# A change to a kernel

A Trainium2 kernel in raw Bass. Each change is traced through the code before it is run; then its result is given, and at the end why.

## The inputs

From the reference program:

~~~python
kernel_name = 'mk_adj_preln_d2_adj_r2_79a6ce'
~~~

The reference program's inputs, by name, type and shape:

~~~text
x: float32 [4096, 128]
adj: float32 [4096, 4096]
L0_gnn_W0: float32 [128, 128]
L0_gnn_b0: float32 [128]
L0_gnn_W1: float32 [128, 128]
L0_gnn_b1: float32 [128]
L1_gnn_W: float32 [128, 128]
L1_gnn_b: float32 [128]
~~~

## The kernel

This version passes the check below. Parts that the changes do not touch are left out, as marked.

~~~python
from contextlib import ExitStack
import concourse.bass as bass
from concourse import mybir
ALU = mybir.AluOpType
ACT = mybir.ActivationFunctionType
AX_X = mybir.AxisListType.X
F32 = mybir.dt.float32
F32R = mybir.dt.float32r
U8 = mybir.dt.uint8
U16 = mybir.dt.uint16
I32 = mybir.dt.int32
P = 128
EPS_LN = 1e-5
TINY = 2.0 ** -100
SAFE_SCORE = 60.0
def build(nc, x, adj, W0, b0, W1, b1, Wg, bg, out):
    N, E = x.shape
    assert E == P
    BW = 512
    NB = N // BW
    NJ = N // P
    RT = BW // P
    UNITS = NJ // 2
    CC = 1024
    NC = N // CC
    LOADS = NJ * NC
    CHUNKS, NATS, LEAD = 3, 2, 6
    SCALE = float(E) ** -0.5
    SLOTS = 4
    W = E + 1
# ... lines 31 to 34 left out
    hiT_dram = nc.dram_tensor("hiT_scratch", [P, N], F32, kind="Internal").ap()
    loT_dram = nc.dram_tensor("loT_scratch", [P, N], F32, kind="Internal").ap()
    x1_dram = nc.dram_tensor("x1_scratch", [P, NJ, P], F32, kind="Internal").ap()
    with ExitStack() as ctx:
        base = -(-nc.sbuf_base // 32) * 32
        at = {"next": base}
        SIZE = {F32: 4, F32R: 4, U8: 1, U16: 2, I32: 4}
# ... lines 42 to 66 left out
        minus_half, _, _ = place("minus_half", [P, NJ], F32)
# ... lines 68 to 102 left out
        x_in, _, _ = place("x_in", [P, NJ, P], F32, offset=adjT_at + 7 * blk)
        h_in, _, _ = place("h_in", [P, NJ, P], F32, offset=adjT_at + 6 * blk)
# ... lines 105 to 110 left out
        x_mv, _, o = place("x_mv", [P, NJ, 2], F32, offset=o)
        x_var, _, o = place("x_var", [P, NJ], F32, offset=o)
        x_rstd, _, o = place("x_rstd", [P, NJ], F32, offset=o)
# ... lines 114 to 120 left out
        def bank(name, shape):
            return ctx.enter_context(nc.psum_tensor(name, shape, F32))
        pS = bank("pS", [P, 2, 2, BW])
        pAcc = bank("pAcc", [P, 2, BW])
        pTurn = bank("pTurn", [P, BW])
        pMisc = bank("pMisc", [P, BW])
        def sem(name):
            return ctx.enter_context(nc.semaphore(name))
        def each(name, count):
            return [sem(f"{name}{k}") for k in range(count)]
        x_loaded, w_loaded, bias_loaded, col0_loaded = each("x_loaded", NJ // RT), sem("w_loaded"), sem("bias_loaded"), sem("col0_loaded")
        zeroed, consts_ready, node_ready = sem("zeroed"), sem("consts_ready"), sem("node_ready")
        x_stats_made, x_means_made, x_var_ready = sem("x_stats_made"), sem("x_means_made"), sem("x_var_ready")
        x_rstd_ready, h_ready = sem("x_rstd_ready"), sem("h_ready")
        w_turned, w_high_ready, w_low_ready = sem("w_turned"), sem("w_high_ready"), sem("w_low_ready")
        h_turned, high_ready, low_ready = sem("h_turned"), sem("high_ready"), sem("low_ready")
        col0_step, col0_counted, col0_total, nf_ready, rows_ready = (sem("col0_step"), sem("col0_counted"), sem("col0_total"),
                                                                     sem("nf_ready"), sem("rows_ready"))
        feat_made, feat_ready, feat_totalled = each("feat_made", 2), each("feat_ready", 2), each("feat_totalled", 2)
# ... lines 140 to 143 left out
        acc_kept, epi_step = each("acc_kept", 2), each("epi_step", 2)
        h1_turned, h1_high, h1_low, h1_stored = sem("h1_turned"), sem("h1_high"), sem("h1_low"), sem("h1_stored")
# ... lines 146 to 156 left out
        wide_by_dve, wide_by_act, adj_used = sem("wide_by_dve"), sem("wide_by_act"), sem("adj_used")
        agg_kept, res_made, res_ready, res_stored = sem("agg_kept"), sem("res_made"), sem("res_ready"), each("res_stored", 2)
        GROUPS = NJ // RT
        EPI = (7, 5)
        KEEP, PROJECT, FINISH = 11, 16, 22
        PROJECT_FIRST, FINISH_FIRST = 4, 9
        def wait(eng, s, value):
            if value > 0:
                eng.wait_ge(s, value)
        def load_of(k):
            b, c, tt = k // UNITS, k % UNITS // RT, k % RT
            return b, c, tt
        def group_bank(grp):
            return pS[:, (grp // 2) % 2, grp % 2, :]
        def feat_bank(L, grp):
            return pMisc[:, :] if L == 0 else (pMisc[:, :], pTurn[:, :], pMisc[:, :], pAcc[:, 0, :])[grp] if grp < 4 else pAcc[:, 1 - grp % 2, :]
        def adj_unit(b, u):
            return adjT[:, b, u, :].bitcast(U8).rearrange("p (i a) -> p a i", a=2)
        def adj_tile(b, t):
            return adj_unit(b, t // 2)[:, t % 2, :]
        def casts_before(g):
            return min(4 + g + min(g, LEAD - 4), LOADS)
        LATE = NJ - RT
        AGG = [(b, t) for b in range(2) for t in range(LATE)] + [(b, t) for b in range(2) for t in range(LATE, NJ)]
        AGG += [(b, t) for b in range(2, NB) for t in range(NJ)]
        AGG_AT = {bt: k for k, bt in enumerate(AGG)}
        def wide_on_act(k):
            return k % 3 != 2 if k < LATE else k % 2 == 1
        def wide_before(k):
            by_act = sum(wide_on_act(kk) for kk in range(k))
            return by_act, k - by_act
        def split_at(u):
            return u // 2 - 1 if u % 2 == 1 and u >= 3 else None
        def agg_bank(b):
            return pS[:, 0, b % 2, :]
        def project_bank(b, t):
            return pTurn if b == NB - 1 and t >= RT // 2 else pMisc
        def agg_done(b):
            return AGG_AT[b, NJ - 1] + 1
        def second_attention(eng, plain, guarded):
            eng.wait_ge(range_known, 1)
            safe = eng.value_load(all_safe[0:1, 0:1], min_val=0, max_val=1)
            with eng.If(safe == 1):
                plain()
            with eng.Else():
                guarded()
            eng.end_ifs()
# ... lines 204 to 207 left out
            def load_adj(k):
                b, c, tt = load_of(k)
                t = RT * b + tt
                wait(sp, cast_done, k - CHUNKS + 1)
                sp.dma_start(chunk[:, k % CHUNKS, :], adj_rows[t // 2, t % 2, :, c * CC:(c + 1) * CC])\
                    .then_inc(chunk_loaded[k % CHUNKS], 16)
            def turn_adj(k):
                b, c, tt = load_of(k)
                sp.wait_ge(cast_done, k + 1)
                if k == 5 * UNITS:
                    sp.wait_ge(rows_ready, 1)
                    sp.wait_ge(feat_ready[0], GROUPS)
                sp.dma_start_transpose(adjT[:, b, RT * c:RT * (c + 1), tt * P:(tt + 1) * P], nat[:, k % NATS, :].bitcast(U16))\
                    .then_inc(mask_landed[tt], 16)
            def store_h1(b):
                cols = slice(b * BW, (b + 1) * BW)
                sp.wait_ge(h1_high, b + 1)
                sp.dma_start(hiT_dram[:, cols], highT[:, :].bitcast(F32)).then_inc(h1_stored, 16)
                sp.wait_ge(h1_low, b + 1)
                sp.dma_start(loT_dram[:, cols], lowT[:, :].bitcast(F32)).then_inc(h1_stored, 16)
            def load_rows(grp):
                sp.dma_start(x_in[:, RT * grp:RT * (grp + 1), :].rearrange("p (m a) d -> p m (a d)", a=2),
                             x_rows[:, RT // 2 * grp:RT // 2 * (grp + 1), :]).then_inc(x_loaded[grp], 16)
# ... lines 231 to 254 left out
            def load_x(b):
                if b == 0:
                    sp.wait_ge(feat_ready[1], GROUPS)
                    sp.wait_ge(cast_done, LOADS)
                wait(sp, x1_stored, 16 * b)
                wait(sp, z_ready, b)
                sp.dma_start(x_block[:, :, :].rearrange("p (m a) d -> p m (a d)", a=2), x_rows[:, 2 * b:2 * b + 2, :])\
                    .then_inc(x_block_loaded, 16)
            def store_x1(b):
                sp.wait_ge(x1_made, b + 1)
                sp.dma_start(x1_dram[:, RT * b:RT * (b + 1), :], x_block[:, :, :]).then_inc(x1_stored, 16)
# ... lines 266 to 285 left out
        def _(pool):
            nc.gpsimd.memset(ident[:, :], 0.0).then_inc(zeroed, 1)
            nc.gpsimd.memset(ones[:, :], 1.0).then_inc(consts_ready, 1)
            pool.wait_ge(zeroed, 1)
            nc.gpsimd.affine_select(out=ident[:, :], in_=ident[:, :], compare_op=ALU.not_equal, fill=1.0, base=0,
                                    pattern=[[-1, P]], channel_multiplier=1).then_inc(consts_ready, 1)
            nc.gpsimd.iota(node[:, :], pattern=[[2 * P, UNITS], [1, 2]], base=0, channel_multiplier=2).then_inc(node_ready, 1)
            pool.dma_start(col0[:, :], adj[:, 0:1].rearrange("(p t) a -> p (t a)", p=P)).then_inc(col0_loaded, 16)
            nc.gpsimd.memset(minus_half[:, :], -0.5).then_inc(consts_ready, 1)
            nc.gpsimd.memset(feat[:, :, E:W], 1.0).then_inc(feat_ones, 1)
            nc.gpsimd.memset(tiny_row[:, E:W], N * TINY).then_inc(consts_ready, 1)
            pool.wait_ge(feat_ones, 1)
            pool.wait_ge(consts_ready, 4)
            def x_normal(grp):
                tiles = slice(RT * grp, RT * (grp + 1))
                pool.wait_ge(x_var_ready, grp + 1)
                nc.gpsimd.tensor_tensor(x_rstd[:, tiles], x_var[:, tiles], minus_half[:, tiles], ALU.pow).then_inc(x_rstd_ready, 1)
                pool.wait_ge(x_rstd_ready, grp + 1)
                for t in range(RT * grp, RT * (grp + 1)):
                    last = nc.gpsimd.tensor_scalar(h_in[:, t, :], x_in[:, t, :], x_mv[:, t, 0:1], x_rstd[:, t:t + 1],
                                                   ALU.subtract, ALU.mult)
                last.then_inc(h_ready, 1)
            def add_total(L, grp):
                wait(pool, feat_totalled[L], grp - 1)
                before = feat[:, 0:RT, 0:E] if grp == 1 else feat_total[:, :, :]
                nc.gpsimd.tensor_tensor(feat_total[:, :, :], before, feat[:, RT * grp:RT * (grp + 1), 0:E], ALU.add)\
                    .then_inc(feat_totalled[L], 1)
            def root_x1(b):
                pool.wait_ge(x1_var, b + 1)
                wait(pool, shift_ready, b)
                nc.gpsimd.tensor_tensor(rstd[:, :], var_eps[:, :], minus_half[:, 0:RT], ALU.pow).then_inc(x1_rstd, 1)
            def plain():
                for b in range(NB - 1):
                    root_x1(b)
            def guarded():
                for b in range(NB):
                    pool.wait_ge(row_max_step, (b + 1) * UNITS * 2)
                    nc.gpsimd.partition_all_reduce(max_all, row_max, P, bass.bass_isa.ReduceOp.max).then_inc(max_spread, 1)
                    if b < NB - 1:
                        root_x1(b)
            for grp in range(4):
                x_normal(grp)
            for grp in range(1, GROUPS):
                pool.wait_ge(feat_ready[0], grp + 1)
                add_total(0, grp)
                if grp + 3 < GROUPS:
                    x_normal(grp + 3)
            pool.wait_ge(deg_ready, 1)
            nc.gpsimd.tensor_tensor(dinv[:, :], deg[:, :], minus_half[:, :], ALU.pow).then_inc(dinv_ready, 1)
            pool.wait_ge(feat_ready[1], GROUPS)
            pool.wait_ge(epi_step[0], NB * EPI[0])
            for grp in range(1, GROUPS):
                add_total(1, grp)
            second_attention(pool, plain, guarded)
            root_x1(NB - 1)
            pool.wait_ge(x1_loaded, 16)
            pool.wait_ge(bg_loaded, 16)
            for b in range(NB):
                rows = x1[:, RT * b:RT * (b + 1), :]
# ... lines 345 to 347 left out
        def _(act):
            for k, w in enumerate((W0, W1, Wg)):
                act.dma_start(w_in[:, k, :], w).then_inc(w_loaded, 16)
            def cast_adj(k):
                b, c, tt = load_of(k)
                t = RT * b + tt
                act.wait_ge(chunk_loaded[k % CHUNKS], 16 * (k // CHUNKS + 1))
                if k >= NATS:
                    act.wait_ge(mask_landed[(k - NATS) % RT], 16 * ((k - NATS) // RT + 1))
                nc.scalar.activation(nat[:, k % NATS, :], chunk[:, k % CHUNKS, :], ACT.Copy,
                                     accum_out=deg_part[:, t, c:c + 1]).then_inc(cast_done, 1)
            def high_of_x(grp):
                act.wait_ge(h_turned, grp + 1)
                nc.scalar.activation(high[:, grp * BW:(grp + 1) * BW], pTurn[:, :], ACT.Relu).then_inc(high_ready, 1)
            act.wait_ge(w_turned, 3)
            nc.scalar.activation(W0T_high[:, :], pMisc[:, 0:P], ACT.Copy).then_inc(w_high_ready, 1)
            nc.scalar.activation(W1T_high[:, :], pMisc[:, P:2 * P], ACT.Copy).then_inc(w_high_ready, 1)
            nc.scalar.activation(WgT[:, :], pMisc[:, 2 * P:3 * P], ACT.Copy).then_inc(w_high_ready, 1)
            cast_adj(0)
            high_of_x(0)
            cast_adj(1)
            high_of_x(1)
            cast_adj(2)
            cast_adj(3)
            def keep_acc(L, b):
                act.wait_ge(prob_used[L], (b + 1) * UNITS)
                if L == 0:
                    wait(act, h1_stored, 32 * b)
                    wait(act, h1_low, b)
                else:
                    wait(act, x1_made, b)
                nc.scalar.activation(mixed[:, :, :].rearrange("p (k t) d -> p k (t d)", k=2), pAcc[:, :, 0:2 * W],
                                     ACT.Copy).then_inc(acc_kept[L], 1)
            def high_of_h1(b):
                act.wait_ge(h1_turned, b + 1)
                act.wait_ge(epi_step[0], b * EPI[0] + 6)
                if b == NB - 1:
                    act.wait_ge(scores_ready[0], NB * UNITS)
                dst = highT[:, :] if b < NB - 1 else high[:, b * BW:(b + 1) * BW]
                nc.scalar.activation(dst, pTurn[:, :], ACT.Copy).then_inc(h1_high, 1)
            def high_of_z(grp):
                act.wait_ge(z_ready, grp + 1)
                act.wait_ge(scores_ready[1], (NB - 1) * UNITS + min((RT // 2) * (grp + 1), UNITS))
                tiles = slice(RT * grp, RT * (grp + 1))
                nc.scalar.activation(z_high[:, tiles, :], z[:, tiles, :], ACT.Relu).then_inc(z_high_ready, 1)
            def attention(L):
                for b in range(NB):
                    for u in range(UNITS):
                        g = b * UNITS + u
                        if L == 1 and g < 2:
                            act.wait_ge(early_scores, g + 1)
                        else:
                            act.wait_ge(scores_ready[L], g + 1)
                        wait(act, prob_used[L], g - 1)
                        nc.scalar.activation(prob[:, u % 2, :, :], pS[:, u % 2, :, :], ACT.Exp,
                                             scale=SCALE).then_inc(exp_ready[L], 1)
                        if u == 0 and b > 0:
                            keep_acc(L, b - 1)
                        if L == 0 and b == 0 and u % 2 == 1 and u // 2 + 2 < GROUPS:
                            high_of_x(u // 2 + 2)
                        if L == 0:
                            for k in range(casts_before(g), casts_before(g + 1)):
                                cast_adj(k)
                        if L == 0 and b > 0 and u == 6:
                            high_of_h1(b - 1)
                        if L == 1 and b == NB - 1 and split_at(u) is not None:
                            high_of_z(split_at(u))
# ... lines 415 to 417 left out
            def guarded():
                for b in range(NB):
                    for u in range(UNITS):
                        act.wait_ge(shifted, b * UNITS + u + 1)
                        nc.scalar.activation(scan, scan, ACT.Exp, scale=SCALE).then_inc(exp_ready[1], 1)
                    if b < NB - 1:
                        keep_acc(1, b)
                for grp in range(GROUPS - 1):
                    high_of_z(grp)
# ... lines 427 to 435 left out
            def keep_agg(b, half=None):
                act.wait_ge(adj_used, agg_done(b))
                wait(act, res_made, b)
                cols = slice(0, BW) if half is None else slice(half * BW // 2, (half + 1) * BW // 2)
                nc.scalar.activation(aggT[:, cols], agg_bank(b)[:, cols], ACT.Copy).then_inc(agg_kept, 1)
# ... lines 441 to 457 left out
        def _(dve):
            def x_variances(grp):
                tiles = range(RT * grp, RT * (grp + 1))
                dve.wait_ge(x_loaded[grp], 16)
                for t in tiles:
                    last = nc.vector.bn_stats(x_stats[:, t, :], x_in[:, t, :])
                last.then_inc(x_stats_made, 1)
                dve.wait_ge(x_stats_made, grp + 1)
                for t in tiles:
                    last = nc.vector.bn_aggr(x_mv[:, t, :], x_stats[:, t, :])
                last.then_inc(x_means_made, 1)
                dve.wait_ge(x_means_made, grp + 1)
                sl = slice(tiles[0], tiles[-1] + 1)
                nc.vector.tensor_scalar(x_var[:, sl], x_mv[:, sl, 1], EPS_LN, None, ALU.add).then_inc(x_var_ready, 1)
            def low_of_x(grp):
                cols = slice(grp * BW, (grp + 1) * BW)
                dve.wait_ge(high_ready, grp + 1)
                nc.vector.scalar_tensor_tensor(out=low[:, cols], in0=pTurn[:, :], scalar=0.0,
                                               in1=high[:, cols].bitcast(F32), op0=ALU.max,
                                               op1=ALU.subtract).then_inc(low_ready, 1)
            def keep_feat(L, grp):
                dve.wait_ge(feat_made[L], grp + 1)
                row = bias0 if L == 0 else bias1
                nc.vector.tensor_tensor(feat[:, RT * grp:RT * (grp + 1), 0:E],
                                        feat_bank(L, grp).rearrange("p (t d) -> p t d", t=RT),
                                        row[:, :].rearrange("p (a d) -> p a d", a=1).broadcast_to([P, RT, P]),
                                        ALU.add).then_inc(feat_ready[L], 1)
            def count_rows(step):
                if step == 0:
                    dve.wait_ge(col0_loaded, 16)
# ... lines 488 to 492 left out
                else:
                    dve.wait_ge(col0_total, 1)
                    nc.vector.tensor_copy(nf_rows[:, :], pMisc[:, 3 * P:3 * P + 1]).then_inc(nf_ready, 1)
                    dve.wait_ge(nf_ready, 1)
                    dve.wait_ge(col0_step, 2)
                    nc.vector.tensor_scalar(attends[:, :], node_f[:, :], nf_rows[:, 0:1], None, ALU.is_ge).then_inc(col0_step, 1)
                    dve.wait_ge(col0_step, 3)
                    nc.vector.tensor_scalar(keeps[:, :], attends[:, :], -0.5, 1.0, ALU.mult, ALU.add).then_inc(rows_ready, 1)
            def prepare_at(u):
                if u % 2 == 0 and u // 2 + 3 < GROUPS:
                    x_variances(u // 2 + 3)
                if u % 2 == 1 and u // 2 + 2 < GROUPS:
                    low_of_x(u // 2 + 2)
                if u % 2 == 1 and u // 2 + 1 < GROUPS:
                    keep_feat(0, u // 2 + 1)
                if u == 12:
                    count_rows(0)
                if u == 14:
                    count_rows(1)
                if u == 15:
                    tiny(0)
            x_variances(0)
            x_variances(1)
            dve.wait_ge(w_high_ready, 3)
            nc.vector.tensor_tensor(W0T_low[:, :], pMisc[:, 0:P], W0T_high[:, :].bitcast(F32), ALU.subtract)\
                .then_inc(w_low_ready, 1)
            nc.vector.tensor_tensor(W1T_low[:, :], pMisc[:, P:2 * P], W1T_high[:, :].bitcast(F32), ALU.subtract)\
                .then_inc(w_low_ready, 1)
            low_of_x(0)
            x_variances(2)
            low_of_x(1)
            dve.wait_ge(bias_loaded, 32)
            dve.wait_ge(feat_ones, 1)
            dve.wait_ge(consts_ready, 4)
            keep_feat(0, 0)
            def tiny(L):
                dve.wait_ge(tiny_made[L], 1)
                nc.vector.tensor_scalar(tiny_row[:, 0:E], pMisc[:, 0:E], TINY, None, ALU.mult).then_inc(tiny_ready[L], 1)
            def epilogue(L, b, step):
                s = epi_step[L]
                done = b * EPI[L]
                tiles = slice(RT * b, RT * (b + 1))
                rows = mixed[:, :, 0:E]
                if step == 0:
                    dve.wait_ge(acc_kept[L], b + 1)
                    dve.wait_ge(tiny_ready[L], 1)
                    dve.wait_ge(rows_ready, 1)
                    nc.vector.tensor_tensor(mixed[:, :, :], mixed[:, :, :],
                                            tiny_row[:, :].rearrange("p (a d) -> p a d", a=1).broadcast_to([P, RT, W]),
                                            ALU.add).then_inc(s, 1)
                elif step == 1:
                    dve.wait_ge(s, done + 1)
                    nc.vector.reciprocal(rec[:, :], mixed[:, :, E]).then_inc(s, 1)
                elif step == 2:
                    dve.wait_ge(s, done + 2)
                    nc.vector.tensor_tensor(share[:, :], rec[:, :], attends[:, tiles], ALU.mult).then_inc(s, 1)
                elif step == 3:
                    dve.wait_ge(s, done + 3)
                    for t in range(RT):
                        last = nc.vector.scalar_tensor_tensor(out=mixed[:, t, 0:E], in0=mixed[:, t, 0:E],
                                                              scalar=share[:, t:t + 1], in1=feat[:, RT * b + t, 0:E],
                                                              op0=ALU.mult, op1=ALU.add)
                    last.then_inc(s, 1)
                elif step == 4:
                    dve.wait_ge(s, done + 4)
                    nc.vector.scalar_tensor_tensor(
                        out=rows, in0=rows, scalar=0.0,
                        in1=keeps[:, tiles].rearrange("p (t a) -> p t a", a=1).broadcast_to([P, RT, E]),
                        op0=ALU.max, op1=ALU.mult).then_inc(s, 1)
            def norms(b, step):
                if step == 0:
                    dve.wait_ge(epi_step[0], b * EPI[0] + 5)
                    wait(dve, h1_stored, 32 * b)
                    nc.vector.tensor_tensor(square[:, :, :], mixed[:, :, 0:E], mixed[:, :, 0:E], ALU.mult)\
                        .then_inc(epi_step[0], 1)
                else:
                    dve.wait_ge(epi_step[0], b * EPI[0] + 6)
                    nc.vector.tensor_reduce(norm[:, RT * b:RT * (b + 1)], square[:, :, :], AX_X, ALU.add)\
                        .then_inc(epi_step[0], 1)
            def low_of_h1(b):
                dve.wait_ge(h1_high, b + 1)
                cols = slice(b * BW, (b + 1) * BW)
                part_high, part_low = (highT[:, :], lowT[:, :]) if b < NB - 1 else (high[:, cols], low[:, cols])
                nc.vector.tensor_tensor(part_low, pTurn[:, :], part_high.bitcast(F32), ALU.subtract).then_inc(h1_low, 1)
            def residual(b):
                dve.wait_ge(epi_step[1], b * EPI[1] + 5)
                dve.wait_ge(x_block_loaded, 16 * (b + 1))
                nc.vector.tensor_tensor(x_block[:, :, :], x_block[:, :, :], mixed[:, :, 0:E], ALU.add).then_inc(x1_made, 1)
            def statistics(b):
                dve.wait_ge(x1_made, b + 1)
                for t in range(RT):
                    last = nc.vector.bn_stats(stats[:, t, :], x_block[:, t, :])
                last.then_inc(x1_stats, 1)
            def means(b):
                dve.wait_ge(x1_stats, b + 1)
                for t in range(RT):
                    last = nc.vector.bn_aggr(mean_var[:, t, :], stats[:, t, :])
                last.then_inc(x1_means, 1)
            def variances(b):
                dve.wait_ge(x1_means, b + 1)
                nc.vector.tensor_scalar(var_eps[:, :], mean_var[:, :, 1], EPS_LN, None, ALU.add).then_inc(x1_var, 1)
            def scales(b):
                dve.wait_ge(x1_rstd, b + 1)
                dve.wait_ge(dinv_ready, 1)
                nc.vector.tensor_tensor(row_scale[:, :], rstd[:, :], dinv[:, RT * b:RT * (b + 1)], ALU.mult)\
                    .then_inc(scale_ready, 1)
            def shifts(b):
                dve.wait_ge(scale_ready, b + 1)
                nc.vector.scalar_tensor_tensor(out=row_shift[:, :], in0=mean_var[:, :, 0], scalar=-1.0, in1=row_scale[:, :],
                                               op0=ALU.mult, op1=ALU.mult).then_inc(shift_ready, 1)
            def normal(b):
                dve.wait_ge(shift_ready, b + 1)
                for t in range(RT):
                    last = nc.vector.tensor_scalar(z[:, RT * b + t, :], x_block[:, t, :], row_scale[:, t:t + 1],
                                                   row_shift[:, t:t + 1], ALU.mult, ALU.add)
                last.then_inc(z_ready, 1)
            def add_self_loops(b):
                for t in range(RT):
                    diag = adj_tile(b, RT * b + t)[:, t * P:(t + 1) * P]
                    last = nc.vector.tensor_tensor(diag, diag, ident[:, :], ALU.add)
                last.then_inc(self_loops, 1)
# ... lines 614 to 626 left out
            def second_epilogue_at(b, u):
# ... lines 628 to 638 left out
                elif u == 5:
                    means(b)
                    variances(b)
                elif u == 10:
                    scales(b)
                    shifts(b)
                elif u == 11:
                    normal(b)
            def low_of_z(grp):
                dve.wait_ge(z_high_ready, grp + 1)
                tiles = slice(RT * grp, RT * (grp + 1))
                nc.vector.scalar_tensor_tensor(out=z_low[:, tiles, :], in0=z[:, tiles, :], scalar=0.0,
                                               in1=z_high[:, tiles, :].bitcast(F32), op0=ALU.max,
                                               op1=ALU.subtract).then_inc(z_low_ready, 1)
            def attention(L):
                for b in range(NB):
                    for u in range(UNITS):
                        g = b * UNITS + u
                        if L == 0 and u % RT == 0:
                            for tt in range(RT):
                                dve.wait_ge(mask_landed[tt], 16 * (g // RT + 1))
                        pr = prob[:, u % 2, :, :]
                        dve.wait_ge(exp_ready[L], g + 1)
                        nc.vector.tensor_tensor(pr, pr, adj_unit(b, u), ALU.mult).then_inc(prob_ready[L], 1)
                        if L == 0 and b == 0:
                            prepare_at(u)
                        if L == 1 and b == 0 and u == 10:
                            tiny(L)
                        if b > 0:
                            (first_epilogue_at if L == 0 else second_epilogue_at)(b - 1, u)
                        if L == 1 and b == NB - 1 and split_at(u) is not None:
                            low_of_z(split_at(u))
            attention(0)
            dve.wait_ge(prob_used[0], NB * UNITS)
            last = NB - 1
            for step in range(4):
                epilogue(0, last, step)
            keep_feat(1, 0)
            epilogue(0, last, 4)
            norms(last, 0)
            norms(last, 1)
            keep_feat(1, 1)
            dve.wait_ge(epi_step[0], NB * EPI[0])
            nc.vector.tensor_reduce(largest[:, :], norm[:, :], AX_X, ALU.max).then_inc(norm_top, 1)
            keep_feat(1, 2)
            low_of_h1(last)
            for grp in range(3, 6):
                keep_feat(1, grp)
            dve.wait_ge(norm_turned, 1)
            nc.vector.tensor_reduce(top[:, :], pMisc[0:1, P:2 * P], AX_X, ALU.max).then_inc(norm_row, 1)
            dve.wait_ge(norm_row, 1)
            nc.vector.tensor_scalar(all_safe[:, :], top[:, :], SAFE_SCORE / SCALE, None, ALU.is_le).then_inc(range_known, 1)
            keep_feat(1, 6)
            keep_feat(1, 7)
            dve.wait_ge(cast_done, LOADS)
            nc.vector.tensor_reduce(deg[:, :], deg_part[:, :, :], AX_X, ALU.add).then_inc(deg_summed, 1)
            dve.wait_ge(deg_summed, 1)
            nc.vector.tensor_scalar(deg[:, :], deg[:, :], 1.0, None, ALU.add).then_inc(deg_ready, 1)
            def guarded():
                tiny(1)
                for b in range(NB):
                    for u in range(UNITS):
                        g = b * UNITS + u
                        dve.wait_ge(scan_scores, g + 1)
                        if u == 0:
                            wait(dve, prob_used[1], b * UNITS)
                        wait(dve, row_max_step, 2 * g)
                        nc.vector.tensor_tensor(scan, pS[:, u % 2, :, :], adj_unit(b, u), ALU.mult).then_inc(masked, 1)
                        dve.wait_ge(masked, g + 1)
                        if u == 0:
                            wait(dve, max_spread, b)
                            nc.vector.tensor_copy(row_max, scan[:, 0, :]).then_inc(row_max_step, 1)
                        else:
                            nc.vector.tensor_tensor(row_max, row_max, scan[:, 0, :], ALU.max).then_inc(row_max_step, 1)
                        dve.wait_ge(row_max_step, 2 * g + 1)
                        nc.vector.tensor_tensor(row_max, row_max, scan[:, 1, :], ALU.max).then_inc(row_max_step, 1)
                    dve.wait_ge(max_spread, b + 1)
                    for u in range(UNITS):
                        g = b * UNITS + u
                        dve.wait_ge(scores_ready[1], g + 1)
                        wait(dve, prob_used[1], g)
                        for h in range(2):
                            last = nc.vector.tensor_tensor(scan[:, h, :], pS[:, u % 2, h, :], max_all, ALU.subtract)
                        last.then_inc(shifted, 1)
                        dve.wait_ge(exp_ready[1], g + 1)
                        nc.vector.scalar_tensor_tensor(out=scan, in0=scan, scalar=3e38, in1=adj_unit(b, u),
                                                       op0=ALU.min, op1=ALU.mult).then_inc(prob_ready[1], 1)
                    if b < NB - 1:
                        for u in range(UNITS):
                            second_epilogue_at(b, u)
                for grp in range(GROUPS - 1):
                    low_of_z(grp)
# ... lines 731 to 782 left out
        def _(pe):
            def product3(dst, a_high, a_low, b_high, b_low):
                nc.tensor.matmul(dst, a_high, b_high, start=True, stop=False)
                nc.tensor.matmul(dst, a_high, b_low, start=False, stop=False)
                return nc.tensor.matmul(dst, a_low, b_high, start=False, stop=True)
            def turn_h(grp):
                pe.wait_ge(h_ready, grp + 1)
                wait(pe, low_ready, grp)
                for t in range(4):
                    mm = nc.tensor.transpose(pTurn[:, t * P:(t + 1) * P], h_in[:, 4 * grp + t, :], ident[:, :])
                mm.then_inc(h_turned, 1)
            def make_feat(L, grp):
                if L == 0:
                    pe.wait_ge(low_ready, grp + 1)
                elif grp < NB - 1:
                    pe.wait_ge(h1_loaded[grp], 32)
                else:
                    pe.wait_ge(h1_low, NB)
                if L == 0:
                    wait(pe, feat_ready[0], grp - 0)
                else:
                    if grp == 3:
                        pe.wait_ge(acc_kept[0], NB)
                    wait(pe, feat_ready[1], grp - 1)
                WT_high, WT_low = (W0T_high, W0T_low) if L == 0 else (W1T_high, W1T_low)
                for t in range(4):
                    cols = slice((RT * grp + t) * P, (RT * grp + t + 1) * P)
                    mm = product3(feat_bank(L, grp)[:, t * P:(t + 1) * P], high[:, cols], low[:, cols],
                                  WT_high[:, :], WT_low[:, :])
                mm.then_inc(feat_made[L], 1)
            def sum_feat(L):
                pe.wait_ge(feat_totalled[L], GROUPS - 1)
                if L == 0:
                    pe.wait_ge(nf_ready, 1)
                for t in range(RT):
                    mm = nc.tensor.matmul(pMisc[:, 0:E], ones[:, :], feat_total[:, t, :], start=(t == 0), stop=(t == RT - 1))
                mm.then_inc(tiny_made[L], 1)
            pe.wait_ge(consts_ready, 4)
            pe.wait_ge(w_loaded, 48)
            for k in range(3):
                nc.tensor.transpose(pMisc[:, k * P:(k + 1) * P], w_in[:, k, :], ident[:, :]).then_inc(w_turned, 1)
            turn_h(0)
            turn_h(1)
            def unit_scores(b, u):
                rows = slice(b * BW, (b + 1) * BW)
                for h in range(2):
                    cols = slice((2 * u + h) * P, (2 * u + h + 1) * P)
                    mm = product3(pS[:, u % 2, h, :], high[:, cols], low[:, cols], high[:, rows], low[:, rows])
                return mm
            def first_scores(g):
                pe.wait_ge(h1_loaded[0], 32)
                unit_scores(0, g).then_inc(early_scores, 1)
            def scores(L, g):
                wait(pe, exp_ready[L], g - 1)
                if L == 0 and g < UNITS and g % 2 == 0:
                    pe.wait_ge(low_ready, g // 2 + 1)
                unit_scores(g // UNITS, g % UNITS).then_inc(scores_ready[L], 3 if L == 1 and g == 2 else 1)
            def mix(L, b, u, buf):
                pe.wait_ge(prob_ready[L], b * UNITS + u + 1)
                if u == 0:
                    wait(pe, acc_kept[L], b)
                if L == 0 and b == 0 and u % 2 == 0:
                    pe.wait_ge(feat_ready[0], u // 2 + 1)
                for h in range(2):
                    first, last = u == 0 and h == 0, u == UNITS - 1 and h == 1
                    for t in range(RT):
                        mm = nc.tensor.matmul(pAcc[:, t // 2, (t % 2) * W:(t % 2 + 1) * W],
                                              prob[:, buf, h, t * P:(t + 1) * P], feat[:, 2 * u + h, :],
                                              start=(first and t % 2 == 0), stop=(last and t % 2 == 1),
                                              skip_group_check=True)
                mm.then_inc(prob_used[L], 1)
            def turn_h1(b):
                pe.wait_ge(epi_step[0], b * EPI[0] + 5)
                wait(pe, h1_low, b)
                if b == NB - 1:
                    pe.wait_ge(feat_ready[1], 2)
                for t in range(RT):
                    mm = nc.tensor.transpose(pTurn[:, t * P:(t + 1) * P], mixed[:, t, 0:E], ident[:, :])
                mm.then_inc(h1_turned, 1)
            def prepare_at(u):
                if u % 2 == 0 and u // 2 + 2 < GROUPS:
                    turn_h(u // 2 + 2)
                if u % 2 == 1 and u // 2 + 1 < GROUPS:
                    make_feat(0, u // 2 + 1)
                if u == 14:
                    pe.wait_ge(col0_counted, 1)
                    pe.wait_ge(feat_ready[0], GROUPS)
                    nc.tensor.matmul(pMisc[:, 3 * P:3 * P + 1], ones[:, :], col0_sum[:, :], start=True, stop=True)\
                        .then_inc(col0_total, 1)
                if u == 15:
                    sum_feat(0)
            def attention(L):
                if L == 0:
                    scores(L, 0)
                if L == 0:
                    pe.wait_ge(w_low_ready, 2)
                    make_feat(0, 0)
                for b in range(NB):
                    for u in range(UNITS):
                        g = b * UNITS + u
                        if g + 1 < NB * UNITS and (L == 0 or g > 0):
                            scores(L, g + 1)
                        if L == 0 and b == 0:
                            prepare_at(u)
                        if L == 1 and b == 0 and u == 8:
                            sum_feat(L)
                        if L == 0 and b > 0 and u == 5:
                            turn_h1(b - 1)
                        mix(L, b, u, u % 2)
            def guarded():
                sum_feat(1)
                for b in range(NB):
                    for u in range(UNITS):
                        g = b * UNITS + u
                        if u < 2:
                            wait(pe, shifted, b * UNITS)
                        else:
                            pe.wait_ge(masked, g - 1)
                        unit_scores(b, u).then_inc(scan_scores, 1)
                    pe.wait_ge(max_spread, b + 1)
                    for u in range(UNITS):
                        if u >= 2:
                            pe.wait_ge(shifted, b * UNITS + u - 1)
                        unit_scores(b, u).then_inc(scores_ready[1], 1)
                        mix(1, b, u, 0)
            attention(0)
            make_feat(1, 0)
            make_feat(1, 1)
            pe.wait_ge(exp_ready[0], NB * UNITS)
            first_scores(0)
            make_feat(1, 2)
            make_feat(1, 3)
            turn_h1(NB - 1)
            make_feat(1, 4)
            make_feat(1, 5)
            first_scores(1)
            pe.wait_ge(norm_top, 1)
            pe.wait_ge(feat_ready[1], 3)
            nc.tensor.transpose(pMisc[0:1, P:2 * P], largest[:, :], ident[:, :]).then_inc(norm_turned, 1)
            make_feat(1, 6)
            make_feat(1, 7)
            pe.wait_ge(feat_ready[1], GROUPS)
            second_attention(pe, lambda: attention(1), guarded)
            def project(b, tiles=range(RT)):
                pe.wait_ge(agg_kept, b + 1 + (b == NB - 1 and tiles[0] > 0))
                wait(pe, res_ready, b)
                for t in tiles:
                    mm = nc.tensor.matmul(project_bank(b, t)[:, t * P:(t + 1) * P], aggT[:, t * P:(t + 1) * P], WgT[:, :],
                                          start=True, stop=True)
                mm.then_inc(res_made, 1)
            pe.wait_ge(exp_ready[1], NB * UNITS)
            for k, (b, t) in enumerate(AGG):
# ... lines 935 to 941 left out
                if t == 0:
                    wait(pe, agg_kept, b - 1)
                nc.tensor.matmul(agg_bank(b), z_high[:, t, :], adj_wide[:, k % SLOTS, :], start=(t == 0), stop=False)
                nc.tensor.matmul(agg_bank(b), z_low[:, t, :], adj_wide[:, k % SLOTS, :], start=False,
# ... lines 946 to 952 left out
_INS = ['x', 'adj', 'L0_gnn_W0', 'L0_gnn_b0', 'L0_gnn_W1', 'L0_gnn_b1', 'L1_gnn_W', 'L1_gnn_b']
_OUTS = [((4096, 128), 'float32')]
def kernel(**inputs):
# ... lines 956 to 961 left out
    for name in _INS:
        a = _np.ascontiguousarray(inputs[name])
        arrays[f"in_{name}_dram"] = a
        args.append(nc.dram_tensor(f"in_{name}_dram", a.shape, _mybir.dt.from_np(a.dtype), kind="ExternalInput").ap())
    for i, (shape, dtype) in enumerate(_OUTS):
        dt = _mybir.dt.from_np(_np.dtype(dtype))
        args.append(nc.dram_tensor(f"out_{i}_dram", shape, dt, kind="ExternalOutput").ap())
# ... lines 969 to 972 left out
~~~

## The check

Each version is built for the chip and then run in the instruction-level simulator with its race detector on. The run must end, and the outputs must be finite and agree with the reference within bounds. A version can fail by a data race, a semaphore race, a deadlock, NaN or inf, wrong values, a read of memory that it has not written, or a refusal by the build. The simulator fills memory that was never written with NaN and refuses most reads of bytes that still belong to an earlier tile.

## Change 1, to the kernel above

~~~diff
--- before.py
+++ after.py
@@ -131,7 +131,7 @@
         x_loaded, w_loaded, bias_loaded, col0_loaded = each("x_loaded", NJ // RT), sem("w_loaded"), sem("bias_loaded"), sem("col0_loaded")
         zeroed, consts_ready, node_ready = sem("zeroed"), sem("consts_ready"), sem("node_ready")
         x_stats_made, x_means_made, x_var_ready = sem("x_stats_made"), sem("x_means_made"), sem("x_var_ready")
-        x_rstd_ready, h_ready = sem("x_rstd_ready"), sem("h_ready")
+        x_rstd_ready, h_ready, h_ready_late = sem("x_rstd_ready"), sem("h_ready"), sem("h_ready_late")
         w_turned, w_high_ready, w_low_ready = sem("w_turned"), sem("w_high_ready"), sem("w_low_ready")
         h_turned, high_ready, low_ready = sem("h_turned"), sem("high_ready"), sem("low_ready")
         col0_step, col0_counted, col0_total, nf_ready, rows_ready = (sem("col0_step"), sem("col0_counted"), sem("col0_total"),
@@ -157,6 +157,8 @@
         wide_by_dve, wide_by_act, adj_used = sem("wide_by_dve"), sem("wide_by_act"), sem("adj_used")
         agg_kept, res_made, res_ready, res_stored = sem("agg_kept"), sem("res_made"), sem("res_ready"), each("res_stored", 2)
         GROUPS = NJ // RT
+        EARLY = 2
+        AHEAD = 4
         EPI = (7, 5)
         KEEP, PROJECT, FINISH = 11, 16, 22
         PROJECT_FIRST, FINISH_FIRST = 4, 9
@@ -169,7 +171,7 @@
         def group_bank(grp):
             return pS[:, (grp // 2) % 2, grp % 2, :]
         def feat_bank(L, grp):
-            return pMisc[:, :] if L == 0 else (pMisc[:, :], pTurn[:, :], pMisc[:, :], pAcc[:, 0, :])[grp] if grp < 4 else pAcc[:, 1 - grp % 2, :]
+            return pMisc[:, :] if L == 0 else (pMisc[:, :], pTurn[:, :], pAcc[:, 0, :], pAcc[:, 1, :])[grp] if grp < 4 else (pMisc, pTurn)[grp % 2][:, :]
         def adj_unit(b, u):
             return adjT[:, b, u, :].bitcast(U8).rearrange("p (i a) -> p a i", a=2)
         def adj_tile(b, t):
@@ -297,14 +299,15 @@
             pool.wait_ge(feat_ones, 1)
             pool.wait_ge(consts_ready, 4)
             def x_normal(grp):
-                tiles = slice(RT * grp, RT * (grp + 1))
-                pool.wait_ge(x_var_ready, grp + 1)
-                nc.gpsimd.tensor_tensor(x_rstd[:, tiles], x_var[:, tiles], minus_half[:, tiles], ALU.pow).then_inc(x_rstd_ready, 1)
                 pool.wait_ge(x_rstd_ready, grp + 1)
                 for t in range(RT * grp, RT * (grp + 1)):
                     last = nc.gpsimd.tensor_scalar(h_in[:, t, :], x_in[:, t, :], x_mv[:, t, 0:1], x_rstd[:, t:t + 1],
                                                    ALU.subtract, ALU.mult)
-                last.then_inc(h_ready, 1)
+                last.then_inc(h_ready_late, 1)
+            def x_root(grp):
+                tiles = slice(RT * grp, RT * (grp + 1))
+                pool.wait_ge(x_var_ready, grp + 1)
+                nc.gpsimd.tensor_tensor(x_rstd[:, tiles], x_var[:, tiles], minus_half[:, tiles], ALU.pow).then_inc(x_rstd_ready, 1)
             def add_total(L, grp):
                 wait(pool, feat_totalled[L], grp - 1)
                 before = feat[:, 0:RT, 0:E] if grp == 1 else feat_total[:, :, :]
@@ -315,27 +318,33 @@
                 wait(pool, shift_ready, b)
                 nc.gpsimd.tensor_tensor(rstd[:, :], var_eps[:, :], minus_half[:, 0:RT], ALU.pow).then_inc(x1_rstd, 1)
             def plain():
+                totals()
                 for b in range(NB - 1):
                     root_x1(b)
+            def totals():
+                pool.wait_ge(epi_step[0], NB * EPI[0])
+                for grp in range(1, GROUPS):
+                    pool.wait_ge(feat_ready[1], grp + 1)
+                    add_total(1, grp)
             def guarded():
+                totals()
                 for b in range(NB):
                     pool.wait_ge(row_max_step, (b + 1) * UNITS * 2)
                     nc.gpsimd.partition_all_reduce(max_all, row_max, P, bass.bass_isa.ReduceOp.max).then_inc(max_spread, 1)
                     if b < NB - 1:
                         root_x1(b)
             for grp in range(4):
-                x_normal(grp)
+                x_root(grp)
+                if grp >= EARLY:
+                    x_normal(grp)
             for grp in range(1, GROUPS):
                 pool.wait_ge(feat_ready[0], grp + 1)
                 add_total(0, grp)
                 if grp + 3 < GROUPS:
+                    x_root(grp + 3)
                     x_normal(grp + 3)
             pool.wait_ge(deg_ready, 1)
             nc.gpsimd.tensor_tensor(dinv[:, :], deg[:, :], minus_half[:, :], ALU.pow).then_inc(dinv_ready, 1)
-            pool.wait_ge(feat_ready[1], GROUPS)
-            pool.wait_ge(epi_step[0], NB * EPI[0])
-            for grp in range(1, GROUPS):
-                add_total(1, grp)
             second_attention(pool, plain, guarded)
             root_x1(NB - 1)
             pool.wait_ge(x1_loaded, 16)
@@ -359,11 +368,11 @@
             def high_of_x(grp):
                 act.wait_ge(h_turned, grp + 1)
                 nc.scalar.activation(high[:, grp * BW:(grp + 1) * BW], pTurn[:, :], ACT.Relu).then_inc(high_ready, 1)
+            cast_adj(0)
             act.wait_ge(w_turned, 3)
             nc.scalar.activation(W0T_high[:, :], pMisc[:, 0:P], ACT.Copy).then_inc(w_high_ready, 1)
             nc.scalar.activation(W1T_high[:, :], pMisc[:, P:2 * P], ACT.Copy).then_inc(w_high_ready, 1)
             nc.scalar.activation(WgT[:, :], pMisc[:, 2 * P:3 * P], ACT.Copy).then_inc(w_high_ready, 1)
-            cast_adj(0)
             high_of_x(0)
             cast_adj(1)
             high_of_x(1)
@@ -469,6 +478,12 @@
                 dve.wait_ge(x_means_made, grp + 1)
                 sl = slice(tiles[0], tiles[-1] + 1)
                 nc.vector.tensor_scalar(x_var[:, sl], x_mv[:, sl, 1], EPS_LN, None, ALU.add).then_inc(x_var_ready, 1)
+            def x_normal(grp):
+                dve.wait_ge(x_rstd_ready, grp + 1)
+                for t in range(RT * grp, RT * (grp + 1)):
+                    last = nc.vector.tensor_scalar(h_in[:, t, :], x_in[:, t, :], x_mv[:, t, 0:1], x_rstd[:, t:t + 1],
+                                                   ALU.subtract, ALU.mult)
+                last.then_inc(h_ready, 1)
             def low_of_x(grp):
                 cols = slice(grp * BW, (grp + 1) * BW)
                 dve.wait_ge(high_ready, grp + 1)
@@ -512,14 +527,17 @@
                 if u == 15:
                     tiny(0)
             x_variances(0)
-            x_variances(1)
-            dve.wait_ge(w_high_ready, 3)
+            x_normal(0)
+            dve.wait_ge(w_high_ready, 1)
             nc.vector.tensor_tensor(W0T_low[:, :], pMisc[:, 0:P], W0T_high[:, :].bitcast(F32), ALU.subtract)\
                 .then_inc(w_low_ready, 1)
+            x_variances(1)
+            x_normal(1)
+            low_of_x(0)
+            x_variances(2)
+            dve.wait_ge(w_high_ready, 3)
             nc.vector.tensor_tensor(W1T_low[:, :], pMisc[:, P:2 * P], W1T_high[:, :].bitcast(F32), ALU.subtract)\
                 .then_inc(w_low_ready, 1)
-            low_of_x(0)
-            x_variances(2)
             low_of_x(1)
             dve.wait_ge(bias_loaded, 32)
             dve.wait_ge(feat_ones, 1)
@@ -639,10 +657,10 @@
                 elif u == 5:
                     means(b)
                     variances(b)
-                elif u == 10:
+                elif u == 7:
                     scales(b)
                     shifts(b)
-                elif u == 11:
+                elif u == 8:
                     normal(b)
             def low_of_z(grp):
                 dve.wait_ge(z_high_ready, grp + 1)
@@ -662,7 +680,9 @@
                         nc.vector.tensor_tensor(pr, pr, adj_unit(b, u), ALU.mult).then_inc(prob_ready[L], 1)
                         if L == 0 and b == 0:
                             prepare_at(u)
-                        if L == 1 and b == 0 and u == 10:
+                        if L == 1 and b == 0 and u % 2 == 1 and u // 2 + AHEAD < GROUPS:
+                            keep_feat(1, u // 2 + AHEAD)
+                        if L == 1 and b == 0 and u == 14:
                             tiny(L)
                         if b > 0:
                             (first_epilogue_at if L == 0 else second_epilogue_at)(b - 1, u)
@@ -671,30 +691,28 @@
             attention(0)
             dve.wait_ge(prob_used[0], NB * UNITS)
             last = NB - 1
-            for step in range(4):
+            for step in range(5):
                 epilogue(0, last, step)
+            norms(last, 0)
             keep_feat(1, 0)
-            epilogue(0, last, 4)
-            norms(last, 0)
             norms(last, 1)
             keep_feat(1, 1)
             dve.wait_ge(epi_step[0], NB * EPI[0])
             nc.vector.tensor_reduce(largest[:, :], norm[:, :], AX_X, ALU.max).then_inc(norm_top, 1)
-            keep_feat(1, 2)
             low_of_h1(last)
-            for grp in range(3, 6):
-                keep_feat(1, grp)
             dve.wait_ge(norm_turned, 1)
             nc.vector.tensor_reduce(top[:, :], pMisc[0:1, P:2 * P], AX_X, ALU.max).then_inc(norm_row, 1)
             dve.wait_ge(norm_row, 1)
             nc.vector.tensor_scalar(all_safe[:, :], top[:, :], SAFE_SCORE / SCALE, None, ALU.is_le).then_inc(range_known, 1)
-            keep_feat(1, 6)
-            keep_feat(1, 7)
+            for grp in range(2, AHEAD):
+                keep_feat(1, grp)
             dve.wait_ge(cast_done, LOADS)
             nc.vector.tensor_reduce(deg[:, :], deg_part[:, :, :], AX_X, ALU.add).then_inc(deg_summed, 1)
             dve.wait_ge(deg_summed, 1)
             nc.vector.tensor_scalar(deg[:, :], deg[:, :], 1.0, None, ALU.add).then_inc(deg_ready, 1)
             def guarded():
+                for grp in range(AHEAD, GROUPS):
+                    keep_feat(1, grp)
                 tiny(1)
                 for b in range(NB):
                     for u in range(UNITS):
@@ -786,7 +804,10 @@
                 nc.tensor.matmul(dst, a_high, b_low, start=False, stop=False)
                 return nc.tensor.matmul(dst, a_low, b_high, start=False, stop=True)
             def turn_h(grp):
-                pe.wait_ge(h_ready, grp + 1)
+                if grp < EARLY:
+                    pe.wait_ge(h_ready, grp + 1)
+                else:
+                    pe.wait_ge(h_ready_late, grp - EARLY + 1)
                 wait(pe, low_ready, grp)
                 for t in range(4):
                     mm = nc.tensor.transpose(pTurn[:, t * P:(t + 1) * P], h_in[:, 4 * grp + t, :], ident[:, :])
@@ -801,9 +822,12 @@
                 if L == 0:
                     wait(pe, feat_ready[0], grp - 0)
                 else:
-                    if grp == 3:
+                    if grp == 2:
                         pe.wait_ge(acc_kept[0], NB)
-                    wait(pe, feat_ready[1], grp - 1)
+                    if grp >= 4:
+                        pe.wait_ge(range_known, 1)
+                        pe.wait_ge(feat_ready[1], grp - 1)
+                        pe.wait_ge(h1_low, NB)
                 WT_high, WT_low = (W0T_high, W0T_low) if L == 0 else (W1T_high, W1T_low)
                 for t in range(4):
                     cols = slice((RT * grp + t) * P, (RT * grp + t + 1) * P)
@@ -841,8 +865,8 @@
                 pe.wait_ge(prob_ready[L], b * UNITS + u + 1)
                 if u == 0:
                     wait(pe, acc_kept[L], b)
-                if L == 0 and b == 0 and u % 2 == 0:
-                    pe.wait_ge(feat_ready[0], u // 2 + 1)
+                if b == 0 and u % 2 == 0:
+                    pe.wait_ge(feat_ready[L], u // 2 + 1)
                 for h in range(2):
                     first, last = u == 0 and h == 0, u == UNITS - 1 and h == 1
                     for t in range(RT):
@@ -884,12 +908,16 @@
                             scores(L, g + 1)
                         if L == 0 and b == 0:
                             prepare_at(u)
-                        if L == 1 and b == 0 and u == 8:
+                        if L == 1 and b == 0 and u % 2 == 1 and u // 2 + AHEAD < GROUPS:
+                            make_feat(1, u // 2 + AHEAD)
+                        if L == 1 and b == 0 and u == 13:
                             sum_feat(L)
                         if L == 0 and b > 0 and u == 5:
                             turn_h1(b - 1)
                         mix(L, b, u, u % 2)
             def guarded():
+                for grp in range(AHEAD, GROUPS):
+                    make_feat(1, grp)
                 sum_feat(1)
                 for b in range(NB):
                     for u in range(UNITS):
@@ -907,21 +935,16 @@
                         mix(1, b, u, 0)
             attention(0)
             make_feat(1, 0)
-            make_feat(1, 1)
             pe.wait_ge(exp_ready[0], NB * UNITS)
             first_scores(0)
-            make_feat(1, 2)
-            make_feat(1, 3)
+            make_feat(1, 1)
             turn_h1(NB - 1)
-            make_feat(1, 4)
-            make_feat(1, 5)
             first_scores(1)
             pe.wait_ge(norm_top, 1)
-            pe.wait_ge(feat_ready[1], 3)
+            pe.wait_ge(feat_ready[1], 1)
             nc.tensor.transpose(pMisc[0:1, P:2 * P], largest[:, :], ident[:, :]).then_inc(norm_turned, 1)
-            make_feat(1, 6)
-            make_feat(1, 7)
-            pe.wait_ge(feat_ready[1], GROUPS)
+            for grp in range(2, AHEAD):
+                make_feat(1, grp)
             second_attention(pe, lambda: attention(1), guarded)
             def project(b, tiles=range(RT)):
                 pe.wait_ge(agg_kept, b + 1 + (b == NB - 1 and tiles[0] > 0))
~~~

### Trace

1. The hunks, in order.
- Semaphores: adds `h_ready_late`. Constants: adds EARLY=2, AHEAD=4.
- `feat_bank(1,·)` becomes pMisc, pTurn, pAcc0, pAcc1, pMisc, pTurn, pMisc, pTurn.
- Pool: `x_root` is split from `x_normal`, whose groups 2..7 count on `h_ready_late`. `totals()` moves inside both branches.
- ACT: `cast_adj(0)` goes ahead of the three weight copies (chunk, nat, pMisc).
- DVE prologue: gains `x_normal(0/1)`. W0T_low waits `w_high_ready` 1, and W1T_low moves later.
- Second epilogue: scales/shifts move from u=10 to 7, normal from 11 to 8.
- DVE attention(1): `keep_feat(1,4..7)` at u=1,3,5,7, and tiny at u=14. The bridge between the attentions is reordered, and guarded gets the four keeps.
- PE: `turn_h` waits are split, `make_feat` waits change, mix waits `feat_ready[L]`, make_feat 4..7 move into attention, `sum_feat(1)` goes to u=13, and the bridge is reordered.

2. Sizes: NB=8, NJ=32, RT=4, UNITS=16, GROUPS=8, LOADS=128.
Pool runs x_root(0), x_root(1), x_root(2), x_normal(2), x_root(3), x_normal(3). DVE runs x_variances(0), then `dve.wait_ge(x_rstd_ready, 1)`. x_root(0) needs `x_var_ready` 1, already posted, and `consts_ready` 4, which Pool alone raises. No cycle there.
x_root(1) needs `x_var_ready` 2. DVE gets there after `w_high_ready` 1, which needs ACT's cast_adj(0) and `w_turned` 3. PE transposes the weights before turn_h(0), so that wait is met. cast_adj(0) needs only chunk 0; load_adj(0) waits on nothing, though its place in SP's order is left out.

3. Who writes h_in? Groups 0 and 1 come from DVE under `h_ready` 1, 2, and groups 2..7 from Pool under `h_ready_late` 1..6. `turn_h(7)` waits 7-2+1=6, and Pool posts exactly six. x_mv is DVE's own, fenced by `x_means_made`; x_rstd is Pool's, fenced by `x_rstd_ready`. The operands are fp32 [P,1] scalars in SBUF, legal on VectorE. Each semaphore has one incrementing engine.
Further along: low_of_x(0) needs `high_ready` 1, from turn_h(0). turn_h(1) needs `h_ready` 2 and `low_ready` 1. DVE issues x_normal(1) and low_of_x(0) before low_of_x(1), so the order closes.

4. pMisc in the prologue. DVE's `W0T_low` reads pMisc[:,0:P] after `w_high_ready` 1. ACT may still be reading pMisc[:,P:2P] and [:,2P:3P] for W1T_high and WgT. Is this a fault? Neither engine writes the bank, and W0T_high's bytes are fenced by the first increment, so no value hazard is possible in the code's own terms. The Trainium skill's PSUM page does say that ScalarE and VectorE reads of one bank × quadrant at the same time collide on silicon. On hardware that is a real hazard. Whether the simulator's detector reports read against read is not shown; the question stays open. The next PE write of that bank, make_feat(0,0), waits `w_low_ready` 2, and W1T_low follows `w_high_ready` 3, so all ACT and DVE reads precede it.

5. Bridge, PE: make_feat(1,0) in pMisc; first_scores(0); make_feat(1,1) in pTurn; turn_h1(7); first_scores(1); norm transpose; make_feat(1,2), (1,3).
DVE: epilogue steps 0..4 bring epi_step[0] to 54. norms 0 makes it 55. keep_feat(1,0). norms 1 waits 49+6=55 and gives 56. keep_feat(1,1), largest, low_of_h1(7).
turn_h1(7) waits 54, `h1_low` 7 and `feat_ready[1]` 2, so pTurn's feature product has been read before it is overwritten. ACT's high_of_h1(7) follows `h1_turned` 8, and DVE's low follows `h1_high` 8. The norm transpose needs pMisc freed by keep_feat(1,0), and `pe.wait_ge(feat_ready[1], 1)` gives that.

6. pAcc0 and pAcc1 for groups 2 and 3: `if grp == 2: pe.wait_ge(acc_kept[0], NB)` puts ACT's last keep_acc first, and it holds for group 3 by PE's program order. Does mix(1,0,0) overwrite these banks before keep_feat(1,2/3) reads them, now that `feat_ready[1] >= GROUPS` is gone? mix waits `prob_ready[1]` 1. DVE raises it only after keep_feat(1,2), (1,3) and the deg operations, the second of which waits `deg_summed`. The Trainium skill gives VectorE a strict FIFO and holds a next op until the pipe drains, so the increment follows both reads. Closed.

7. Later features. make_feat(1,4) at u=1 waits `range_known` 1, `feat_ready[1]` 3 and `h1_low` 8.
- pMisc: its last reader is `top`, which precedes norm_row and all_safe. Closed by `range_known`.
- Group 5 in pTurn: the last reader is low_of_h1(7). Closed by `h1_low` 8.
- Group 6 needs keep 4: waits 5.
- Group 7 needs keep 5: waits 6.

Can it lock? At u=5 PE waits for keep 4, issued by DVE at u=1 after exp 2 and `feat_made` 5. At u=7 it waits for keep 5, issued at DVE u=3. exp 4 needs scores 3, issued at PE u=2, and `prob_used` 2, from mix 1. Both precede.

8. Reads of feat: mix u=8 reads tiles 16,17 (group 4) and waits `feat_ready[1]` 5; u=14 waits 8 for group 7; u=0 waits 1.
Scores also lost the earlier blanket of h1 waits. Unit u uses columns of group u//2. Units 2..7 use groups 1..3, whose `h1_loaded` was waited in the bridge. Unit 8 is issued at u=7, with group 4 waited at u=1. Unit 10 is issued at u=9, group 5 waited at u=3. Unit 12 uses group 6, waited at u=5. Unit 14 uses group 7, covered by `h1_low` 8. All closed.

9. Totals. Pool passes `range_known`, waits epi_step[0] 56 and then `feat_ready[1]` grp+1 for grp 1..7, so every block is read after its write. feat_total's earlier reader, sum_feat(0), lies behind `tiny_ready[0]`, which epilogue 0 waited.
sum_feat(1) at PE u=13 waits `feat_totalled[1]` 7. That implies `feat_ready` 8, so keep_feat(1,6) has left pMisc. DVE's tiny at u=14 waits `tiny_made` while PE's u=13 depends only on Pool and earlier units; no cycle. epilogue(1,0,0) comes at b=1, after tiny. SP's load_x waits `feat_ready[1]` 8, now reached at DVE b=0, u=7.

10. Second epilogue: scales(b) at u=7 waits `x1_rstd` b+1. Pool's root_x1(b) needs `x1_var` from u=5 and `shift_ready` b. root_x1(0) follows totals, which do not depend on b=1. normal(b) at u=8 waits `shift_ready`. For b=6 z_ready 7 is made at unit 8 of the last block, and split group 6 is used at u=15. Where z is placed is left out (`place` lines), so an overlay cannot be judged.

11. Guarded branch: PE runs make_feat 4..7 and then sum_feat; DVE runs keeps 4..7 and then tiny; Pool runs totals first. The thresholds 3, 4, 5, 6 are met in turn.

12. Weighing. The pAcc reuse by mix(1,0,0) is the riskiest new write, and `prob_ready[1]` behind keep_feat(1,3) closes it. The one open item is step 4, two unordered reads of pMisc by ACT and DVE. It would surface as a bank conflict if read pairs are counted. No data hazard, cycle or missing write was found, so a pass is the forecast, with B as the main alternative.

Verdict before the run: it passes the check (chance of passing: 72 in 100).

### Result

The version failed with a data race.

~~~text
PsumBankConflict: PSUM bank conflict (core 0): DVE READ(pMisc) and the earlier Activation READ(pMisc) both use PSUM bank 7, partitions 0-31, and nothing orders them: the earlier instruction is Activation instruction #7 and engine DVE is only synchronized with Activation instructions through #5.
Prior Instruction I-974 : ACT Activation out=[dt.float32@WgT_57_set:[[128, 128], [1, 128]]] in=[dt.float32@pMisc_set+256:[[512, 128], [1, 128]], 0, 1, 0] func=ActivationFunctionType.Copy  update:S[w_high_ready]++1
Current Instruction I-2877 : DVE TensorTensor wait:S[w_high_ready]>=1 out=[dt.float32r@W0T_low_99_set:[[128, 128], [1, 128]]] in=[dt.float32@pMisc_set:[[512, 128], [1, 128]], dt.float32@W0T_high_98_set:[[128, 128], [1, 128]]] op=AluOpType.subtract  update:S[w_low_ready]++1
~~~

## Trying a fix

Step 4 found this fault. The message's DVE read is `W0T_low` behind `w_high_ready` 1; the Activation read, instruction #7, is the `WgT` copy, which raises the third count. The wait has to cover all three copies, so it must ask for 3.

~~~diff
--- before.py
+++ after.py
@@ -529,5 +529,5 @@
             x_variances(0)
             x_normal(0)
-            dve.wait_ge(w_high_ready, 1)
+            dve.wait_ge(w_high_ready, 3)
             nc.vector.tensor_tensor(W0T_low[:, :], pMisc[:, 0:P], W0T_high[:, :].bitcast(F32), ALU.subtract)\
                 .then_inc(w_low_ready, 1)
~~~

With 3 counted, all of ACT's reads of `pMisc` precede `W0T_low`, and PE's next write there waits `w_low_ready` 2. No cycle arises: the copies need only `cast_adj(0)` and `w_turned` 3, neither of which needs `W0T_low`. The later wait for 3 becomes redundant. The remaining risk is a fault that this early stop hid, in the bridge or in the moved features; the printed waits there appear to close. Chance of passing: 83 in 100.

The patched version passed the check.

The pass bears out the fault named in step 4, and the patch cures it: all three ACT reads of `pMisc` now precede DVE's first. The patched version was not run on a chip. It gives up the overlap of `W0T_low` with the second and third weight copies; the rest of the change stays. Moving `W0T_low` below the later `dve.wait_ge(w_high_ready, 3)` would order the same reads.

## Why change 1 failed

Two engines may not access one PSUM bank × quadrant at once, reads against reads and disjoint columns included; the Trainium skill's PSUM page gives this rule, and the check enforces it. Before the change, the wait for all three weight copies protected the subtraction. For ScalarE and VectorE reads that overlap on trn2, the page measures `PSUM_COLLISION`, status 1004, and mostly wrong data, so on a chip `W0T_low` and the weight copies could come out wrong whenever these reads overlap.

The trace in hindsight. Step 4 found the exact pair and called it a real hazard on hardware, but it also ruled out a fault of values on grounds that do not bear on a bank conflict: "Neither engine writes the bank, and W0T_high's bytes are fenced by the first increment, so no value hazard is possible in the code's own terms." A bank conflict needs no write and no shared bytes, and the PSUM page cited in that step says that colliding reads return wrong data. The step left open whether read pairs are counted; the result shows that they are. Step 12 then ranked this open item below a pass.

Step 6 closed on a claim that VectorE "holds a next op until the pipe drains". The VectorE page warns that this drain is no data-visibility fence and that an op that is not held starts earlier. The patched version keeps that reuse of `pAcc` and passed the check, which shows no fault there in the simulator and settles nothing about the chip.

To carry over. When a change lowers, moves or drops a wait ahead of a PSUM access, list every access by another engine to that bank and quadrant that the old wait covered, reads and disjoint columns included, and ask what still orders each one.
